# GNN layer kernel: edge loop regrouped to two edge groups per trip, with generator-based node stages, paired partial-sum flushes, and new prefetch distances and bounds

A Trainium2 kernel in Tile, reviewed for correctness before it was run.

## The reference

~~~python
import numpy as np
import jax
import jax.numpy as jnp
def _softmax(x, axis=-1):
    return jax.nn.softmax(x, axis=axis)
def _gelu(x):
    return jax.nn.gelu(x, approximate=True)
def _silu(x):
    return jax.nn.silu(x)
def _sigmoid(x):
    return jax.nn.sigmoid(x)
def _layernorm(x, axis=-1, eps=1e-05):
    m = jnp.mean(x, axis=axis, keepdims=True)
    v = jnp.var(x, axis=axis, keepdims=True)
    return (x - m) / jnp.sqrt(v + eps)
def _scatter_add(tgt, idx, src, axis=0):
    return tgt.at[idx].add(src)
def _segment_sum(src, seg, n):
    return jax.ops.segment_sum(src, seg, n)
kernel_name = 'mk_gnn_resnorm_d1_gnn_r8_42d599'
def setup_inputs(seed: int=0):
    np.random.seed(seed)
    _w = jnp.asarray
    def _rec_inputs():
        import jax
        import jax.numpy as jnp
        _gk = jax.random.key(seed)
        x = -0.000202 + 1 * jax.random.normal(jax.random.fold_in(_gk, 1), (6250, 128), jnp.float32)
        src = jax.random.randint(jax.random.fold_in(_gk, 2), (100000,), 0, 6250, jnp.int32)
        dst = jnp.minimum((6250 * jax.random.uniform(jax.random.fold_in(_gk, 3), (100000,)) ** 2.0).astype(jnp.int32), 49999)
        _o = jnp.argsort(dst, stable=True)
        src = src[_o]
        dst = dst[_o]
        return (x, src, dst)
    x, src, dst = _rec_inputs()
    def _L0_gnn_setup():
        import jax, jax.numpy as jnp
        import numpy as np
        N_NODES = 6250
        N_EDGES = 100000
        NODE_DIM = 128
        HIDDEN = 256
        def _glorot(key, shape):
            fan_in, fan_out = (shape[0], shape[1])
            lim = np.sqrt(6.0 / (fan_in + fan_out)).astype(np.float32)
            return jax.random.uniform(key, shape, jnp.float32, -lim, lim)
        key = jax.random.key(seed)
        ks = jax.random.split(key, 12)
        node_features = jax.random.normal(ks[0], (N_NODES, NODE_DIM), jnp.float32)
        edge_index = jax.random.randint(ks[1], (2, N_EDGES), 0, N_NODES, jnp.int64)
        return {'node_features': node_features, 'edge_index': edge_index, 'Wm1': _glorot(ks[2], (2 * NODE_DIM, HIDDEN)), 'bm1': jnp.zeros((HIDDEN,), jnp.float32), 'Wm2': _glorot(ks[3], (HIDDEN, HIDDEN)), 'bm2': jnp.zeros((HIDDEN,), jnp.float32), 'Wm3': _glorot(ks[4], (HIDDEN, NODE_DIM)), 'bm3': jnp.zeros((NODE_DIM,), jnp.float32), 'Wn1': _glorot(ks[5], (2 * NODE_DIM, HIDDEN)), 'bn1': jnp.zeros((HIDDEN,), jnp.float32), 'Wn2': _glorot(ks[6], (HIDDEN, NODE_DIM)), 'bn2': jnp.zeros((NODE_DIM,), jnp.float32)}
    _L0_gnn_all = _L0_gnn_setup()
    _L0_gnn_in = {k: v for k, v in _L0_gnn_all.items() if k in ('Wm1', 'bm1', 'Wm2', 'bm2', 'Wm3', 'bm3', 'Wn1', 'bn1', 'Wn2', 'bn2')}
    del _L0_gnn_all
    return {'x': x, 'src': src, 'dst': dst, 'L0_gnn_Wm1': _L0_gnn_in['Wm1'], 'L0_gnn_bm1': _L0_gnn_in['bm1'], 'L0_gnn_Wm2': _L0_gnn_in['Wm2'], 'L0_gnn_bm2': _L0_gnn_in['bm2'], 'L0_gnn_Wm3': _L0_gnn_in['Wm3'], 'L0_gnn_bm3': _L0_gnn_in['bm3'], 'L0_gnn_Wn1': _L0_gnn_in['Wn1'], 'L0_gnn_bn1': _L0_gnn_in['bn1'], 'L0_gnn_Wn2': _L0_gnn_in['Wn2'], 'L0_gnn_bn2': _L0_gnn_in['bn2']}
def reference(x, src, dst, L0_gnn_Wm1, L0_gnn_bm1, L0_gnn_Wm2, L0_gnn_bm2, L0_gnn_Wm3, L0_gnn_bm3, L0_gnn_Wn1, L0_gnn_bn1, L0_gnn_Wn2, L0_gnn_bn2):
    import jax
    import jax.numpy as jnp
    def _L0_gnn_ref(node_features, edge_index, Wm1, bm1, Wm2, bm2, Wm3, bm3, Wn1, bn1, Wn2, bn2):
        import jax, jax.numpy as jnp
        import numpy as np
        N_NODES = 6250
        N_EDGES = 100000
        NODE_DIM = 128
        HIDDEN = 256
        def _glorot(key, shape):
            fan_in, fan_out = (shape[0], shape[1])
            lim = np.sqrt(6.0 / (fan_in + fan_out)).astype(np.float32)
            return jax.random.uniform(key, shape, jnp.float32, -lim, lim)
        num_nodes = node_features.shape[0]
        row, col = (edge_index[0], edge_index[1])
        msg_in = jnp.concatenate([node_features[row], node_features[col]], axis=-1)
        h = jax.nn.relu(msg_in @ Wm1 + bm1)
        h = jax.nn.relu(h @ Wm2 + bm2)
        messages = h @ Wm3 + bm3
        agg = jax.ops.segment_sum(messages, col, num_segments=num_nodes)
        count = jax.ops.segment_sum(jnp.ones((messages.shape[0],), messages.dtype), col, num_segments=num_nodes)
        agg = agg / jnp.clip(count, 1.0)[:, None]
        node_in = jnp.concatenate([node_features, agg], axis=-1)
        upd = jax.nn.relu(node_in @ Wn1 + bn1) @ Wn2 + bn2
        return node_features + upd
    edge_index = jnp.stack([src, dst])
    x = _layernorm(x + _L0_gnn_ref(x, edge_index, L0_gnn_Wm1, L0_gnn_bm1, L0_gnn_Wm2, L0_gnn_bm2, L0_gnn_Wm3, L0_gnn_bm3, L0_gnn_Wn1, L0_gnn_bn1, L0_gnn_Wn2, L0_gnn_bn2), axis=-1)
    return x
_drawn_inputs = setup_inputs
def setup_inputs(seed=0):
    import zlib
    import numpy as np
    out = dict(_drawn_inputs(seed))
    spreads = {'L0_gnn_bm1': (0.0, 0.79),
     'L0_gnn_bm2': (0.0, 0.382),
     'L0_gnn_bm3': (0.0, 0.382),
     'L0_gnn_bn1': (0.0, 0.1),
     'L0_gnn_bn2': (0.0, 0.1)}
    factors = {}
    for name, (base, spread) in spreads.items():
        noise = np.random.default_rng([zlib.crc32(name.encode()), seed]).standard_normal(out[name].shape)
        drawn = base * np.exp(spread * noise) if base else spread * noise
        out[name] = jnp.asarray(drawn.astype(out[name].dtype))
    for name, factor in factors.items():
        out[name] = (out[name] * factor).astype(out[name].dtype)
    return out
~~~

## The kernel before

This version passed the check below.

Parts that the change does not touch are left out, as marked.

~~~python
import math
from contextlib import ExitStack
import concourse.bass as bass
import concourse.tile as tile
from concourse import mybir
from concourse.bass import ds
from concourse.masks import make_identity
from concourse._compat import with_exitstack
F32 = mybir.dt.float32
BF16 = mybir.dt.bfloat16
I32 = mybir.dt.int32
AF = mybir.ActivationFunctionType
ALU = mybir.AluOpType
AX = mybir.AxisListType
ENG = mybir.EngineType
PSUM = bass.MemoryType.PSUM
DRAM = bass.MemoryType.DRAM
P = 128
EPS = 1e-5
NONE = 16384
WN = 32
WB = 21
QUADS = 42
HALVES = 54
PAIRS = 80
XS = 1
B_EARLY = 4
AHEAD = 3
B_FROM = 11
@with_exitstack
def kernel_body(
    ctx: ExitStack,
    tc: tile.TileContext,
    x: bass.AP,
    src: bass.AP,
    dst: bass.AP,
    wm1: bass.AP,
    bm1: bass.AP,
# ... lines 39 to 44 left out
    wn2: bass.AP,
    bn2: bass.AP,
    out: bass.AP,
):
    nc = tc.nc
    N, D = x.shape
    E = src.shape[0]
    H = wm1.shape[1]
    HC = H // P
    GT = 4
    GE = GT * P
    HE = 2 * P
    NG = -(-E // GE)
    NGF = E // GE
    LAST = E - NGF * GE
    LT = -(-LAST // P)
    NT = -(-N // P)
    NTF = N // P
    NPAD = NT * P
    NQ = 2 * WN
    R = NG // 2
    assert D == P and HC == 2 and NG == NGF + 1 and NG == 2 * R and R <= P and NG % 4 == 0
    assert E % 16 == 0 and (N - 1) + N // 16 * WB + WB < NONE
    assert LT == 2 and N < NONE and GT * WN == P and NTF % 4 == 0 and NT == NTF + 1 and B_EARLY % 4 == 0
    assert N - 1 + WB + 1 <= NPAD and 3 * WB + 1 == NQ
    assert QUADS % 2 == 0 and QUADS < HALVES < PAIRS < R
    NACC = N + WN
    wide_of = [GT] * (2 * QUADS) + [2] * (2 * (PAIRS - QUADS)) + [1] * (NG - 2 * PAIRS)
    unit_at, units = [], 0
    for g in range(NG):
        unit_at.append(units)
        units += GT // wide_of[g]
    const = ctx.enter_context(tc.tile_pool(name="const", bufs=1))
    dram = ctx.enter_context(tc.tile_pool(name="dram", bufs=1, space=DRAM))
    srcT = const.tile([P, NG, GT], I32, name="srcT")
    srcX = const.tile([P, 2 * XS, GT], I32, name="srcX")
    srcP = const.tile([P, 4, GT], I32, name="srcP")
    dloc = const.tile([P, NG, GT], F32, name="dloc")
    starts_i = const.tile([WN + 1, NG * GT], I32, name="starts_i")
    tilei, uniti = starts_i[0:1], starts_i[WN:WN + 1]
    morei = const.tile([1, NG], I32, name="morei")
    again_i = const.tile([1, 1], I32, name="again_i")
    x_sb = const.tile([P, NT, D], F32, name="x_sb")
    xT = const.tile([P, NT * P], F32, name="xT")
    acc = const.tile([P, HC + 1, NACC], F32, name="acc")
    atab = dram.tile([NT * P, H], F32, name="atab")
    btab = dram.tile([NPAD, 3, H], BF16, name="btab")
    reltab = dram.tile([2, NG, HE], BF16, name="reltab")
    dpad = dram.tile([NG * GE], I32, name="dpad")
    basetab = dram.tile([NG * GT], F32, name="basetab")
    ident = const.tile([P, P], F32, name="ident")
    make_identity(nc, ident)
    iota_n = const.tile([P, 1, WN], F32, name="iota_n")
    nc.gpsimd.iota(iota_n, pattern=[[0, 1], [1, WN]], base=0, channel_multiplier=0,
                   allow_small_or_imprecise_dtypes=True)
    iota_b = const.tile([P, 1, WN], F32, name="iota_b")
    nc.vector.tensor_copy(iota_b, iota_n)
    nc.vector.memset(iota_b[:, :, WB:], 4.0 * NONE)
    row_i = const.tile([P, 1], I32, name="row_i")
    nc.gpsimd.iota(row_i, pattern=[[0, 1]], base=0, channel_multiplier=1)
    in_pairs = const.tile([R, 1], F32, name="in_pairs")
    in_quads = const.tile([R, 1], F32, name="in_quads")
    in_halves = const.tile([R, 1], F32, name="in_halves")
    for t, n in ((in_pairs, PAIRS), (in_quads, QUADS), (in_halves, HALVES)):
        nc.vector.tensor_scalar(t, row_i[:R], float(n), None, op0=ALU.is_lt)
    NB = 2 * P
    pieces = [(n0, min(n0 + NB, N)) for n0 in range(0, N, NB)]
    def due_row(n1):
        u = math.sqrt(n1 / N)
        return math.ceil((u + 5.5 * math.sqrt(u * (1 - u) / E)) * E / (2 * GE))
    due = [min(due_row(n1), R) for _, n1 in pieces]
    ended = const.tile([R, 1], F32, name="ended")
    nc.vector.memset(ended, 0.0)
    made = const.tile([R, 1], F32, name="made")
    nc.vector.tensor_scalar(made, row_i[:R], float(P), float(-WB - 1), op0=ALU.mult, op1=ALU.add)
    nc.vector.tensor_scalar(made, made, float(B_EARLY * P - WB - 1), float(N - 1), op0=ALU.max, op1=ALU.min)
    p_i = const.tile([P, 1], I32, name="p_i")
    for h in range(2):
        nc.gpsimd.iota(p_i[h * NQ:(h + 1) * NQ, :], pattern=[[0, 1]], base=0, channel_multiplier=1)
    nc.vector.tensor_scalar(p_i, p_i, 43.0, None, op0=ALU.mult)
    nc.vector.tensor_scalar(p_i, p_i, 7, None, op0=ALU.logical_shift_right)
    iota_p = const.tile([P, 1], F32, name="iota_p")
    past = const.tile([P, 1], F32, name="past")
    nc.vector.tensor_copy(iota_p, p_i)
    nc.vector.tensor_scalar(past, iota_p, float(WB), 4.0 * NONE, op0=ALU.is_ge, op1=ALU.mult)
    nc.vector.tensor_add(iota_p, iota_p, past)
    row_of = const.tile([P, 1], F32, name="row_of")
    nc.vector.tensor_copy(row_of, row_i)
    for r in due:
        if r < R:
            nc.vector.scalar_tensor_tensor(ended, row_of[:R], float(r), ended, op0=ALU.is_ge, op1=ALU.add)
    nc.vector.tensor_scalar(ended, ended, float(NB), None, op0=ALU.mult)
    ones3 = const.tile([WN, P], BF16, name="ones3")
    nc.vector.tensor_scalar(ones3, row_of[:WN].to_broadcast([WN, P]), 3.0, None, op0=ALU.is_lt)
    term_of = const.tile([WN, 3], F32, name="term_of")
    for k in range(3):
        nc.vector.tensor_scalar(term_of[:, k:k + 1], row_of[:WN], float(k), None, op0=ALU.is_equal)
    eps = const.tile([P, 1], F32, name="eps")
    nc.vector.memset(eps, EPS)
    zero = const.tile([P, 1], F32, name="zero")
    nc.vector.memset(zero, 0.0)
    def load_rows(eng, t, edges):
        row = 2 * GE
        full = E // row // 16 * 16
        eng.dma_start(t[:full, :], edges[: full * row].rearrange("(r e) -> r e", e=row))
        for r in range(full, R):
            n = min(row, E - r * row)
            eng.dma_start(t[r:r + 1, :n], edges[r * row:r * row + n].rearrange("(r e) -> r e", r=1))
    w1 = const.tile([P, 2, H], F32, name="w1")
    w2 = const.tile([P, HC, H], F32, name="w2")
    w3 = const.tile([P, HC, D], F32, name="w3")
    b1 = const.tile([P, HC], F32, name="b1")
    b2 = const.tile([P, HC], F32, name="b2")
    nb2 = const.tile([P, 1, H], F32, name="nb2")
    b3 = const.tile([P, 1], F32, name="b3")
    b23 = const.tile([P, 1], F32, name="b23")
    bu1 = const.tile([P, HC], F32, name="bu1")
    wu1 = const.tile([P, 2, H], F32, name="wu1")
    wu2 = const.tile([P, HC, D], F32, name="wu2")
    bu2t = const.tile([WN, 1, D], BF16, name="bu2t")
    x_flat = x_sb.rearrange("p t d -> p (t d)")
    NH = GT * (H + 1)
    h2s = [x_flat[:, k * NH:(k + 1) * NH].rearrange("p (j h) -> p j h", j=GT) for k in range(4)]
    SPARE = 4 * NH
    WAIT = 3
    assert SPARE + 2 * 3 * H + 2 * H <= NT * P
    b_rows = x_flat[:, SPARE:SPARE + 2 * 3 * H].bitcast(BF16).rearrange("p (t c h) -> p t c h", t=4, c=3)
    b_rest = x_flat[:, SPARE + 2 * 3 * H:SPARE + 2 * 3 * H + 2 * H].rearrange("p (t h) -> p t h", t=2)
    assert 2 * 4 * NB <= NT * P - SPARE
    def node_part(k, at, n):
        at = SPARE + k % 2 * 4 * NB + at * NB
        return x_flat[:, at:at + n * NB]
    acc_flat = acc.rearrange("p c n -> p (c n)")
    def scratch(at, n, p=P):
        return acc_flat[:p, at:at + n]
    x_rows = [scratch(g * GE, GE).rearrange("p (j d) -> p j d", j=GT) for g in range(2 * XS)]
    x_turned = [scratch((2 * XS + k) * GE, GE) for k in range(2)]
    assert (XS + 1) * 2 * GE <= NACC
    def b_terms(t0, pbt, bt, rest):
        m = min(2, NT - t0)
        i = t0 % 4
        terms = bt[:, i:i + m]
        nc.scalar.copy(terms[:, :, 0], pbt[:, :m])
        nc.vector.tensor_sub(rest[:, :m], pbt[:, :m], terms[:, :, 0])
        nc.scalar.copy(terms[:, :, 1], rest[:, :m])
        nc.vector.tensor_sub(terms[:, :, 2], rest[:, :m], terms[:, :, 1])
        if i + m == 4 or t0 + m == NT:
            n0 = (t0 - i) * P
            nc.sync.dma_start(btab[n0:n0 + (i + m) * P].rearrange("(p i) c h -> p i c h", p=P), bt[:, :i + m])
    edge = ExitStack()
    ld = edge.enter_context(tc.tile_pool(name="ld", bufs=4, side="right"))
    with tc.tile_pool(name="prep", bufs=1) as prep, tc.tile_pool(name="pp", bufs=3, space=PSUM) as pp, tc.tile_pool(
        name="pb", bufs=5, space=PSUM
    ) as pb:
        AT = 2 * NACC
        src_i, dst_i = (scratch(AT + k * 2 * GE, 2 * GE, R).bitcast(I32) for k in range(2))
        real, src_f, rel = (scratch(AT + k * 2 * GE, 2 * GE, R) for k in (2, 3, 4))
        dst_f = scratch(AT + 5 * 2 * GE, 2 * GE, R).rearrange("r (s e) -> r s e", s=2)
        assert AT + 6 * 2 * GE <= 3 * NACC
        tail = E // (2 * GE) // 16 * 16
        HEAD = 2 * XS * GT
        src_h = prep.tile([HEAD, P], I32, name="src_h")
        src_hf = prep.tile([HEAD, P], F32, name="src_hf")
        nc.vector.memset(src_i[tail:, :], 0)
        nc.vector.memset(dst_i[tail:, :], NONE)
        with tc.high_priority():
            nc.sync.dma_start(src_h, src[:HEAD * P].rearrange("(c p) -> c p", p=P))
# ... lines 212 to 217 left out
            for n in (4, 8, 8, 8, 8, 8):
                n = min(n, NTF - t)
                nc.sync.dma_start(x_sb[:, t:t + n, :].rearrange("p (b i) d -> p b i d", i=4),
                                  xb[:, t // 4:(t + n) // 4])
                t += n
                if t == 16:
                    load_rows(nc.sync, dst_i, dst)
                elif t == 32:
                    load_rows(nc.sync, src_i, src)
            assert t == NTF
            nc.sync.dma_start(x_sb[:N - NTF * P, NTF, :], x[NTF * P:, :])
        with nc.allow_non_contiguous_dma(reason="a bias, one value a partition"):
            nc.scalar.dma_start(b1, bm1.rearrange("(c p) -> p c", p=P))
        nc.sync.dma_start(nb2[:, 0, :], bm2.rearrange("(o h) -> o h", o=1).to_broadcast([P, H]))
        nc.sync.dma_start(w2, wm2.rearrange("(k p) h -> p k h", p=P))
        nc.vector.memset(xT[:, N:], 0.0)
        RT = 2 * GT
        lm = prep.tile([R, RT], F32, name="lm")
        least = lm
        most = prep.tile([R, RT], F32, name="most")
        span_i = prep.tile([R, RT], I32, name="span_i")
        more = prep.tile([R, 2, RT], F32, name="more")
        offs = prep.tile([R, 2, RT], F32, name="offs")
        first_of = prep.tile([R, RT], F32, name="first_of")
        worst = prep.tile([R, 2, 2], F32, name="worst")
        ints = prep.tile([R, RT + 2], I32, name="ints")
        def by_tile(ap):
            return ap.rearrange("r (k e) -> r k e", e=P)
        def index_work():
            nc.vector.tensor_reduce(least, by_tile(dst_i), AX.X, ALU.min)
            nc.vector.tensor_scalar(least, least, made, None, op0=ALU.min)
            yield
# ... lines 250 to 320 left out
        BLOCKS = -(-NT // 4)
        def heads():
            ph = pp.tile([P, HEAD], F32, name="ph", tag="pp")
# ... lines 324 to 330 left out
        def products(t0, m, k):
            pbt = pb.tile([P, 2, H], F32, name="pbt")
# ... lines 333 to 335 left out
            return pbt
        def a_table(t0, copy, rows):
            m = min(2, NT - t0)
            copy(rows[:, t0 % 4:t0 % 4 + m], products(t0, m, 0)[:, :m])
        def a_store(t0, rows):
            m = min(4, NT - t0)
            nc.sync.dma_start(atab[t0 * P:(t0 + m) * P, :].rearrange("(p i) h -> p i h", p=P), rows[:, :m])
        def turn(t0):
            m = min(4, NT - t0)
            pt = pp.tile([P, 4, P], F32, name="pt", tag="pp")
# ... lines 346 to 350 left out
        def columns(s):
            ps = pp.tile([P, GT, R], F32, name="ps", tag="pp")
            pd = pp.tile([P, GT, R], F32, name="pd", tag="pp")
# ... lines 354 to 362 left out
        for i in range(BLOCKS):
            tiles = range(4 * i, min(4 * i + 4, NT), 2)
            rows = ld.tile([P, GT, H], F32, name="rows")
# ... lines 366 to 379 left out
        for t0 in range(0, B_EARLY, 2):
            b_terms(t0, products(t0, 2, 1), b_rows, b_rest)
    def late_loads():
        nc.sync.dma_start(w3, wm3.rearrange("(k p) h -> p k h", p=P))
        nc.sync.dma_start(wu1, wn1.rearrange("(k p) h -> p k h", p=P))
# ... lines 385 to 389 left out
    with edge, tc.tile_pool(name="wk", bufs=2) as wk, tc.tile_pool(
        name="p1", bufs=2, space=PSUM
    ) as p1, tc.tile_pool(name="p2", bufs=4, space=PSUM) as p2:
        h2s.append(wk.tile([P, GT, H + 1], F32, name="h2_more", bufs=1))
        for t in h2s:
            nc.vector.memset(t[:, :, H:], 1.0)
        def bank():
            return p2.tile([P, 2, H], F32, name="bank")
        def flat_bank():
            return bank().rearrange("p t h -> p (t h)")
        def gather(idx):
            ag = ld.tile([P, GT, H], F32, name="rows")
# ... lines 402 to 407 left out
        def fetch(firsts, nk):
            bw = ld.tile([P, 2, H], BF16, name="terms", bufs=6)
# ... lines 410 to 413 left out
        def places(q):
            rb = ld.tile([P, 4, HE], BF16, name="places", bufs=2)
# ... lines 416 to 419 left out
        def hot_rows(rb):
            oht = wk.tile([P, 2, HE], BF16, name="oht")
            nc.vector.tensor_scalar(oht, rb, iota_p, None, op0=ALU.is_equal)
            return oht
        def hot_nodes(dl, ng, iota):
            oh = wk.tile([P, 2, GT, WN], F32, name="oh", bufs=6)
# ... lines 426 to 429 left out
            return oh
        def x_turn(g):
            px, xt = flat_bank(), x_turned[g % 2]
            for j in range(GT):
# ... lines 434 to 436 left out
        def first_layer(ag, bw, oht, nt, nk, xt=None):
            nh = nt // 2
            ph = p1.tile([P, 2, HC, HE], F32, name="ph")
# ... lines 440 to 457 left out
            h1 = wk.tile([P, HC, GE], F32, name="h1", bufs=3)
# ... lines 459 to 461 left out
            return h1
        def second_layer(h1, h2, nt):
            for j0 in range(0, nt, 2):
                ph2 = bank()
                for j in range(j0, j0 + 2):
                    for c in range(HC):
                        nc.tensor.matmul(ph2[:, j - j0, :], h1[:, c, j * P:(j + 1) * P],
                                         w2[:, c, :], start=(c == 0), stop=(c == HC - 1))
                nc.vector.tensor_tensor(h2[:, j0:j0 + 2, :H], ph2, nb2.to_broadcast([P, 2, H]), op=ALU.max)
        def sums(banks):
            pgs = []
            for windows in banks:
                pg = flat_bank()
                for t in range(max(map(len, windows))):
                    for w, tiles in enumerate(windows):
                        oh, h2 = tiles[t]
                        nc.tensor.matmul(pg[w * WN:(w + 1) * WN, :H + 1], oh, h2, start=(t == 0),
                                         stop=(t == len(tiles) - 1), skip_group_check=True)
                pgs.append(pg)
            return pgs
        def part_of(pgs, nts):
            part = wk.tile([P, 2, H + 1], F32, name="part", bufs=1)
            for i, (pg, nt) in enumerate(zip(pgs, nts)):
                nc.scalar.copy(part[:nt * WN, i], pg[:nt * WN, :H + 1])
            return part
        def turned(part, nts):
            pts = [flat_bank()[:, :2 * (HC + 1) * NQ].rearrange("p (g c q) -> p g c q", g=2, q=NQ) for _ in range(2)]
            for i, nt in enumerate(nts):
                for c in range(HC + 1):
                    for h in range(nt // 2):
                        rows = (part[halves[h], i, c * P:(c + 1) * P] if c < HC
                                else part[halves[h], i, H:].to_broadcast([NQ, P]))
                        nc.tensor.matmul(pts[h][:, i, c, :], rows, ident[halves[h], halves[h]], is_transpose=True,
                                         start=True, stop=True, skip_group_check=True)
            return pts
        def add_up(pts, firsts, nts):
            for h in range(2):
                for i in range(len(nts)):
                    for j in range(2 * h, min(2 * h + 2, nts[i])):
                        window = acc[:, :, ds(firsts[i][j], WN)]
                        k = j % 2 * WN
                        nc.vector.tensor_add(window, window, pts[h][:, i, :, k:k + WN])
        def load_bases(ap, n, engine):
            _, firsts = nc.values_load_multi_w_load_instructions(
                ap[:, :n], engines=(engine,), min_val=0, max_val=N - 1,
                skip_runtime_bounds_check_because="the least of a window's destinations, or that "
                "and further windows, held to the nodes")
            return list(firsts)
        NP = NG // 2
        NTS = [GT if g < NGF else LT for g in range(NG)]
        st = {}
        def nk_of(g):
            return 1 if g < 2 * HALVES else 2
        def make_hot(p):
            ohts[p] = hot_rows(rels[p // 2][:, 2 * (p % 2):2 * (p % 2) + 2])
            ohs[p] = hot_nodes(dloc[:, 2 * p:2 * p + 2, :].rearrange("p g j -> p (g j)"), 2, iota_n)
        def units_of(g):
            q, n = g // 2, wide_of[g]
            tiles = [(ohs[q][:, g % 2, j, :], h2s[g % len(h2s)][:, j, :]) for j in range(NTS[g])]
            return [tiles[j:j + n] for j in range(0, NTS[g], n)]
        PIECE = -(-NACC // 8)
        clears = [acc[:, c, k * PIECE:min((k + 1) * PIECE, NACC)] for c in reversed(range(HC + 1)) for k in range(8)]
        def clear(n):
            for k in range(n):
                if k % 2:
                    nc.scalar.copy(clears[0], zero.to_broadcast(list(clears[0].shape)))
                else:
                    nc.vector.memset(clears[0], 0.0)
                clears.pop(0)
        def shape_of(k):
            w = pieces[k][1] - pieces[k][0]
            n = max(1, w // P)
            return w, n, w // n
        def strided(ap, k):
            w, n, r = shape_of(k)
            return ap.rearrange("p (n i) -> p i n", i=n)
        def x_of(k):
            n0, n1 = pieces[k]
            if n1 - n0 < NB:
                return xT[:, n0:n1]
            at = n0 // (2 * NB) * 2 * NB
            half = slice((n0 - at) // 4, (n0 - at) // 4 + P // 2)
            return xT[:, at:at + 2 * NB].rearrange("p (j i n) -> p i n j", j=2, i=2)[:, :, half]
        def rows_of(tab, k):
            n0, n1 = pieces[k]
            return tab[n0:n1, :].rearrange("(p i) d -> p i d", i=shape_of(k)[1])
        def node_sums(k):
            n0, n1 = pieces[k]
            w, n, r = shape_of(k)
            xr = wk.tile([P, 2, D], F32, name="xr")
            nc.sync.dma_start(xr[:r, :n], rows_of(x, k))
            pmt = flat_bank()
            for c in range(HC):
                nc.tensor.matmul(pmt[:, :w], w3[:, c, :], acc[:, c, n0:n1], start=(c == 0), stop=(c == HC - 1))
            agg, rc = node_part(k, 0, 1)[:, :w], node_part(k, 1, 1)[:, :w]
            nc.vector.tensor_scalar_max(rc, acc[:, HC, n0:n1], 1.0)
            nc.vector.reciprocal(rc, rc)
            by_i = agg.rearrange("p (i n) -> p i n", i=n)
            nc.vector.scalar_tensor_tensor(by_i, strided(acc[:, HC, n0:n1], k), b23, strided(pmt[:, :w], k),
                                           op0=ALU.mult, op1=ALU.add)
            nc.vector.tensor_mul(by_i, by_i, strided(rc, k))
            return agg, xr
        def node_hidden(k, agg, xr):
            w, n, r = shape_of(k)
            put = bank()
            for c in range(HC):
                here = put[:, c, :w]
                if n == 2:
                    here = here.rearrange("p (i n j) -> p i n j", i=2, j=2)
                nc.tensor.matmul(here, wu1[:, 0, c * P:(c + 1) * P], x_of(k), start=(c == 0), stop=False,
                                 skip_group_check=True)
            u = node_part(k, 2, 2).rearrange("p (c n) -> p c n", c=HC)
            for c in range(HC):
                nc.tensor.matmul(put[:, c, :w], wu1[:, 1, c * P:(c + 1) * P], agg, start=False, stop=True,
                                 skip_group_check=True)
            for c in range(HC):
                nc.scalar.activation(u[:, c, :w], put[:, c, :w], AF.Relu, bias=bu1[:, c:c + 1])
            return u, xr
        def node_rows(k, u, xr):
            w, n, r = shape_of(k)
            pot = flat_bank().rearrange("p (i d) -> p i d", d=D)
            nc.tensor.matmul(pot[:r, :n], ones3[:, :r], bu2t.to_broadcast([WN, n, D]), start=True, stop=False,
                             skip_group_check=True)
            for i in range(n):
                for c in range(HC):
                    nc.tensor.matmul(pot[:r, i, :], u[:, c, i * P:i * P + r], wu2[:, c, :],
                                     start=False, stop=(c == HC - 1), skip_group_check=True)
            y = wk.tile([P, 2, D], F32, name="y")
            nc.vector.scalar_tensor_tensor(y[:r, :n], xr[:r, :n], 2.0, pot[:r, :n], op0=ALU.mult, op1=ALU.add)
            stats = wk.tile([P, 2, 6], F32, name="stats")
            mv = wk.tile([P, 2, 2], F32, name="mv")
            for i in range(n):
                nc.vector.bn_stats(stats[:r, i, :], y[:r, i, :])
                nc.vector.bn_aggr(mv[:r, i, :], stats[:r, i, :])
            sd = wk.tile([P, 2], F32, name="sd")
            nc.scalar.activation(sd[:r, :n], mv[:r, :n, 1], AF.Sqrt, bias=eps[:r])
            rs = wk.tile([P, 2], F32, name="rs")
            nc.vector.reciprocal(rs[:r, :n], sd[:r, :n])
            sh = wk.tile([P, 2], F32, name="sh")
            nc.vector.scalar_tensor_tensor(sh[:r, :n], mv[:r, :n, 0], -1.0, rs[:r, :n], op0=ALU.mult, op1=ALU.mult)
            for i in range(n):
                nc.scalar.activation(y[:r, i, :], y[:r, i, :], AF.Identity, bias=sh[:r, i:i + 1], scale=rs[:r, i:i + 1])
            return y
        def node_store(k, y):
            w, n, r = shape_of(k)
            nc.sync.dma_start(rows_of(out, k), y[:r, :n, :])
        def sources(g):
            return srcP[:, g % 4, :] if g > AHEAD else srcT[:, g, :]
        ohs, ohts, rels, jobs = {}, {}, {}, {}
        for g in range(0, 2 * QUADS, 4):
            jobs[g + 3 + WAIT] = range(g, g + 4)
        for g in range(2 * QUADS, 2 * PAIRS, 2):
            jobs[g + 1 + WAIT] = range(g, g + 2)
        for g in range(2 * PAIRS, NG):
            jobs[g + WAIT] = [g]
        B_STEPS = B_FROM + 2 * (NT - B_EARLY) + 2
        added = {g: at + 1 for at, gs in jobs.items() for g in gs}
        begins, step = {}, B_STEPS
        for k, r in enumerate(due):
            step = max(step, max(added[g] for g in range(min(2 * r, NG))))
            begins[step] = k
            step += 2
        assert max(begins) < NG + 5
        hidden, ended_rows, stores = None, None, None
        turning = None
        rels[0] = places(0)
        xts = {0: x_turn(0)}
        make_hot(0)
        for i in range(NG + 10):
            if i == 20:
                late_loads()
                none = wk.tile([16, (NG * GE - E) // 16 + 1], I32, name="none", bufs=1)
                nc.vector.memset(none, NONE)
                nc.sync.dma_start(dpad[E - 16:].rearrange("(p e) -> p e", p=16), none)
                nc.sync.dma_start(dpad[:E].rearrange("(p e) -> p e", p=16), dst.rearrange("(p e) -> p e", p=16))
                bu2 = wk.tile([WN, D], F32, name="bu2", bufs=1)
                bu2_terms = wk.tile([WN, 3, D], BF16, name="bu2_terms", bufs=1)
                nc.sync.dma_start(bu2, bn2.rearrange("(o h) -> o h", o=1).to_broadcast([WN, D]))
            if i < NG:
                bw = fetch(load_bases(tilei[0:1, i * GT:(i + 1) * GT], NTS[i], ENG.SP), nk_of(i))
                if i % 4 == 0 and i + 4 < NG:
                    rels[i // 4 + 1] = places(i // 4 + 1)
                st[i] = dict(bw=bw, ag=gather(sources(i)) if i >= 2 * XS else None)
            g = i - 2
            if g < 0:
                continue
            if turning:
                part, gs, nw = turning
                firsts = load_bases(uniti[0:1, unit_at[gs[0]]:unit_at[gs[0]] + nw], nw, ENG.DVE)
                add_up(turned(part, [nw]), [firsts], [nw])
                turning = None
            if g < NG:
                s = st[g]
                s["h1"] = first_layer(s.pop("ag"), s.pop("bw"), ohts[g // 2][:, g % 2], NTS[g], nk_of(g),
                                      xts.pop(g, None))
                if g + 1 < 2 * XS:
                    xts[g + 1] = x_turn(g + 1)
                if g % 2 == 0 and g + 2 < NG:
                    make_hot(g // 2 + 1)
            if AHEAD < g + AHEAD < NG:
                nc.scalar.copy(srcP[:, (g + AHEAD) % 4, :], srcT[:, g + AHEAD, :])
            if g in jobs:
                gs = jobs.pop(g)
                units_now = [w for k in gs for w in units_of(k)]
                turning = part_of(sums([units_now]), [len(units_now)]), gs, len(units_now)
            if 0 <= g - 1 < NG:
                second_layer(st.pop(g - 1)["h1"], h2s[(g - 1) % len(h2s)], NTS[g - 1])
            if stores:
                node_store(*stores)
            stores = ended_rows and (ended_rows[0], node_rows(*ended_rows))
            ended_rows = hidden and (hidden[0], *node_hidden(*hidden))
            hidden = None
            if g in begins:
                hidden = begins[g], *node_sums(begins[g])
            if g < 6:
                clear(4)
            t0 = B_EARLY + (g - B_FROM) // 2
            if g >= B_FROM and (g - B_FROM) % 4 == 0 and t0 < NT:
                pbt = bank()
                for a in range(min(2, NT - t0)):
                    nc.tensor.matmul(pbt[:, a, :], xT[:, (t0 + a) * P:(t0 + a + 1) * P], w1[:, 1, :],
                                     start=True, stop=True)
                b_terms(t0, pbt, b_rows, b_rest)
            if g == 60:
                most_more = wk.tile([1, 1], F32, name="most_more", bufs=1)
                nc.vector.tensor_reduce(most_more, morei, AX.X, ALU.max)
                nc.vector.tensor_scalar(again_i, most_more, 1.0, None, op0=ALU.min)
                pb3 = bank().rearrange("p t h -> p (t h)")[:, :1]
                for c in range(HC):
                    nc.tensor.matmul(pb3, w3[:, c, :], b2[:, c:c + 1], start=(c == 0), stop=(c == HC - 1))
                nc.vector.tensor_add(b23, b3, pb3)
                for c in range(3):
                    nc.vector.tensor_copy(bu2_terms[:, c], bu2)
                    nc.vector.tensor_sub(bu2, bu2, bu2_terms[:, c])
                nc.vector.tensor_scalar(bu2t[:, 0], bu2_terms[:, 0], term_of[:, :1], None, op0=ALU.mult)
                for c in (1, 2):
                    nc.vector.scalar_tensor_tensor(bu2t[:, 0], bu2_terms[:, c], term_of[:, c:c + 1], bu2t[:, 0],
                                                   op0=ALU.mult, op1=ALU.add)
        assert not st and not jobs and not turning and not clears and not xts
        assert not hidden and not ended_rows and not stores
        turns.close()
        order.close()
        dpad_row = dpad.rearrange("(o e) -> o e", o=1)
        again = nc.values_load(
            again_i[0:1, 0:1], min_val=0, max_val=1,
            skip_runtime_bounds_check_because="0 or 1, by its computation")
        with tc.For_i(0, again, 1):
            with tc.For_i(0, NG, 1) as g:
                more = nc.values_load(
                    morei[0:1, ds(g, 1)], min_val=0, max_val=N // 16,
                    skip_runtime_bounds_check_because="the difference of two nodes over 16")
                dcol = wk.tile([P, GT], I32, name="dcol", bufs=1)
                bcol = wk.tile([P, GT], F32, name="bcol", bufs=1)
                dl = wk.tile([P, GT], F32, name="dl", bufs=1)
                db = wk.tile([P, HE], I32, name="db", bufs=1)
                with nc.allow_non_contiguous_dma(reason="a destination a partition"):
                    nc.sync.dma_start(dcol, dpad[ds(g * GE, GE)].rearrange("(j p) -> p j", p=P))
                for h, half in enumerate(halves):
                    nc.sync.dma_start(db[half], dpad_row[:, ds(g * GE + h * HE, HE)].to_broadcast([NQ, HE]))
                nc.sync.dma_start(bcol, basetab.rearrange("(o t) -> o t", o=1)[:, ds(g * GT, GT)].to_broadcast([P, GT]))
                nc.vector.tensor_sub(dl, dcol, bcol)
                with tc.For_i(0, more, 1):
                    idx = wk.tile([P, GT], I32, name="idx")
                    nc.vector.tensor_copy(idx, srcT[:, ds(g, 1), :].rearrange("p o j -> p (o j)"))
                    pbc = wk.tile([P, 2], F32, name="pbc")
                    for h, half in enumerate(halves):
                        nc.vector.tensor_scalar(pbc[half], bcol[half, 2 * h:2 * h + 2], iota_p[half], None, op0=ALU.add)
                    ti = wk.tile([1, GT], I32, name="ti")
                    nc.vector.tensor_scalar_min(ti, tilei[0:1, ds(g * GT, GT)], float(N - 1))
                    ag, bw = gather(idx), fetch(load_bases(ti, GT, ENG.SP), 2)
                    oht = wk.tile([P, 2, HE], BF16, name="oht")
                    for k in range(2):
                        nc.vector.tensor_scalar(oht[:, 0, k * P:(k + 1) * P], db[:, k * P:(k + 1) * P], pbc[:, k:k + 1],
                                                None, op0=ALU.is_equal)
                    oh = hot_nodes(dl, 1, iota_b)
                    h1 = first_layer(ag, bw, oht[:, 0], GT, 2)
                    second_layer(h1, h2s[0], GT)
                    part = part_of(sums([[[(oh[:, 0, j, :], h2s[0][:, j, :])] for j in range(GT)]]), [GT])
                    add_up(turned(part, [GT]), [load_bases(ti, GT, ENG.DVE)], [GT])
                    for t, by in ((tilei[0:1, ds(g * GT, GT)], float(WB)), (bcol, float(WB)), (dl, -float(WB))):
                        nc.vector.tensor_scalar(t, t, by, None, op0=ALU.add)
            for k in range(len(pieces)):
                node_store(k, node_rows(k, *node_hidden(k, *node_sums(k))))
_INS = ['x', 'src', 'dst', 'L0_gnn_Wm1', 'L0_gnn_bm1', 'L0_gnn_Wm2', 'L0_gnn_bm2', 'L0_gnn_Wm3',
        'L0_gnn_bm3', 'L0_gnn_Wn1', 'L0_gnn_bn1', 'L0_gnn_Wn2', 'L0_gnn_bn2']
_OUTS = [((6250, 128), 'float32')]
def kernel(**inputs):
    import numpy as _np
    import concourse.bacc as _bacc
    import concourse.tile as _tile
    from concourse import mybir as _mybir
    from concourse.bass_utils import run_bass_kernel_spmd as _run
    nc = _bacc.Bacc("TRN2", target_bir_lowering=False, num_devices=1)
    arrays, args = {}, []
    for name in _INS:
        a = _np.ascontiguousarray(inputs[name])
        arrays[f"in_{name}_dram"] = a
        args.append(nc.dram_tensor(f"in_{name}_dram", a.shape, _mybir.dt.from_np(a.dtype), kind="ExternalInput").ap())
    for i, (shape, dtype) in enumerate(_OUTS):
        dt = _mybir.dt.from_np(_np.dtype(dtype))
        args.append(nc.dram_tensor(f"out_{i}_dram", shape, dt, kind="ExternalOutput").ap())
    with _tile.TileContext(nc) as tc:
        kernel_body(tc, *args)
    r = _run(nc, [arrays], core_ids=[0])
    got = tuple(r.results[0][f"out_{i}_dram"] for i in range(len(_OUTS)))
    return got[0]
~~~

## The change

The edge loop now advances two groups of 512 edges per trip. B-table terms are fetched four groups ahead and gathers are issued right after the first layers that precede them. The final groups are flushed two at a time, through two PSUM banks and one `part` tile. The node update becomes one generator, `node_stage`, advanced one stage per step, so that its vector and scalar work is spread between edge work. The `made` bound and `B_FROM` move to match the earlier fetches.

~~~diff
--- before.py
+++ after.py
@@ -24,10 +24,9 @@
 HALVES = 54
 PAIRS = 80
 XS = 1
 B_EARLY = 4
-AHEAD = 3
-B_FROM = 11
+B_FROM = 10
 @with_exitstack
 def kernel_body(
     ctx: ExitStack,
     tc: tile.TileContext,
@@ -115,9 +114,9 @@
     due = [min(due_row(n1), R) for _, n1 in pieces]
     ended = const.tile([R, 1], F32, name="ended")
     nc.vector.memset(ended, 0.0)
     made = const.tile([R, 1], F32, name="made")
-    nc.vector.tensor_scalar(made, row_i[:R], float(P), float(-WB - 1), op0=ALU.mult, op1=ALU.add)
+    nc.vector.tensor_scalar(made, row_i[:R], float(P), float(-5 * P - WB - 1), op0=ALU.mult, op1=ALU.add)
     nc.vector.tensor_scalar(made, made, float(B_EARLY * P - WB - 1), float(N - 1), op0=ALU.max, op1=ALU.min)
     p_i = const.tile([P, 1], I32, name="p_i")
     for h in range(2):
         nc.gpsimd.iota(p_i[h * NQ:(h + 1) * NQ, :], pattern=[[0, 1]], base=0, channel_multiplier=1)
@@ -165,9 +164,8 @@
     x_flat = x_sb.rearrange("p t d -> p (t d)")
     NH = GT * (H + 1)
     h2s = [x_flat[:, k * NH:(k + 1) * NH].rearrange("p (j h) -> p j h", j=GT) for k in range(4)]
     SPARE = 4 * NH
-    WAIT = 3
     assert SPARE + 2 * 3 * H + 2 * H <= NT * P
     b_rows = x_flat[:, SPARE:SPARE + 2 * 3 * H].bitcast(BF16).rearrange("p (t c h) -> p t c h", t=4, c=3)
     b_rest = x_flat[:, SPARE + 2 * 3 * H:SPARE + 2 * 3 * H + 2 * H].rearrange("p (t h) -> p t h", t=2)
     assert 2 * 4 * NB <= NT * P - SPARE
@@ -544,26 +542,26 @@
             return xT[:, at:at + 2 * NB].rearrange("p (j i n) -> p i n j", j=2, i=2)[:, :, half]
         def rows_of(tab, k):
             n0, n1 = pieces[k]
             return tab[n0:n1, :].rearrange("(p i) d -> p i d", i=shape_of(k)[1])
-        def node_sums(k):
+        def node_stage(k, apart):
             n0, n1 = pieces[k]
             w, n, r = shape_of(k)
             xr = wk.tile([P, 2, D], F32, name="xr")
             nc.sync.dma_start(xr[:r, :n], rows_of(x, k))
+            agg, rc = node_part(k, 0, 1)[:, :w], node_part(k, 1, 1)[:, :w]
+            nc.vector.tensor_scalar_max(rc, acc[:, HC, n0:n1], 1.0)
+            nc.vector.reciprocal(rc, rc)
+            if apart:
+                yield
             pmt = flat_bank()
             for c in range(HC):
                 nc.tensor.matmul(pmt[:, :w], w3[:, c, :], acc[:, c, n0:n1], start=(c == 0), stop=(c == HC - 1))
-            agg, rc = node_part(k, 0, 1)[:, :w], node_part(k, 1, 1)[:, :w]
-            nc.vector.tensor_scalar_max(rc, acc[:, HC, n0:n1], 1.0)
-            nc.vector.reciprocal(rc, rc)
             by_i = agg.rearrange("p (i n) -> p i n", i=n)
             nc.vector.scalar_tensor_tensor(by_i, strided(acc[:, HC, n0:n1], k), b23, strided(pmt[:, :w], k),
                                            op0=ALU.mult, op1=ALU.add)
             nc.vector.tensor_mul(by_i, by_i, strided(rc, k))
-            return agg, xr
-        def node_hidden(k, agg, xr):
-            w, n, r = shape_of(k)
+            yield
             put = bank()
             for c in range(HC):
                 here = put[:, c, :w]
                 if n == 2:
@@ -575,11 +573,9 @@
                 nc.tensor.matmul(put[:, c, :w], wu1[:, 1, c * P:(c + 1) * P], agg, start=False, stop=True,
                                  skip_group_check=True)
             for c in range(HC):
                 nc.scalar.activation(u[:, c, :w], put[:, c, :w], AF.Relu, bias=bu1[:, c:c + 1])
-            return u, xr
-        def node_rows(k, u, xr):
-            w, n, r = shape_of(k)
+            yield
             pot = flat_bank().rearrange("p (i d) -> p i d", d=D)
             nc.tensor.matmul(pot[:r, :n], ones3[:, :r], bu2t.to_broadcast([WN, n, D]), start=True, stop=False,
                              skip_group_check=True)
             for i in range(n):
@@ -594,112 +590,124 @@
                 nc.vector.bn_stats(stats[:r, i, :], y[:r, i, :])
                 nc.vector.bn_aggr(mv[:r, i, :], stats[:r, i, :])
             sd = wk.tile([P, 2], F32, name="sd")
             nc.scalar.activation(sd[:r, :n], mv[:r, :n, 1], AF.Sqrt, bias=eps[:r])
+            if apart:
+                yield
             rs = wk.tile([P, 2], F32, name="rs")
             nc.vector.reciprocal(rs[:r, :n], sd[:r, :n])
             sh = wk.tile([P, 2], F32, name="sh")
             nc.vector.scalar_tensor_tensor(sh[:r, :n], mv[:r, :n, 0], -1.0, rs[:r, :n], op0=ALU.mult, op1=ALU.mult)
             for i in range(n):
                 nc.scalar.activation(y[:r, i, :], y[:r, i, :], AF.Identity, bias=sh[:r, i:i + 1], scale=rs[:r, i:i + 1])
-            return y
-        def node_store(k, y):
-            w, n, r = shape_of(k)
+            yield
             nc.sync.dma_start(rows_of(out, k), y[:r, :n, :])
         def sources(g):
-            return srcP[:, g % 4, :] if g > AHEAD else srcT[:, g, :]
+            return srcP[:, g % 4, :] if g == 4 or (g > 4 and g % 2) else srcT[:, g, :]
+        def pace(g):
+            return srcP[:, g % 4, :], srcT[:, g, :]
         ohs, ohts, rels, jobs = {}, {}, {}, {}
         for g in range(0, 2 * QUADS, 4):
-            jobs[g + 3 + WAIT] = range(g, g + 4)
-        for g in range(2 * QUADS, 2 * PAIRS, 2):
-            jobs[g + 1 + WAIT] = range(g, g + 2)
-        for g in range(2 * PAIRS, NG):
-            jobs[g + WAIT] = [g]
+            jobs[g + 6] = range(g, g + 4)
+        for g in range(2 * QUADS, NG, 2):
+            jobs[g + 4] = range(g, g + 2)
         B_STEPS = B_FROM + 2 * (NT - B_EARLY) + 2
-        added = {g: at + 1 for at, gs in jobs.items() for g in gs}
+        added = {g: at + 2 for at, gs in jobs.items() for g in gs}
         begins, step = {}, B_STEPS
         for k, r in enumerate(due):
             step = max(step, max(added[g] for g in range(min(2 * r, NG))))
             begins[step] = k
             step += 2
-        assert max(begins) < NG + 5
-        hidden, ended_rows, stores = None, None, None
+        assert max(begins) < NG + 7
+        nodes, terms, rows = [], {}, {}
+        def late_weights():
+            late_loads()
+            none = wk.tile([16, (NG * GE - E) // 16 + 1], I32, name="none", bufs=1)
+            nc.vector.memset(none, NONE)
+            nc.sync.dma_start(dpad[E - 16:].rearrange("(p e) -> p e", p=16), none)
+            nc.sync.dma_start(dpad[:E].rearrange("(p e) -> p e", p=16), dst.rearrange("(p e) -> p e", p=16))
+            nc.sync.dma_start(bu2, bn2.rearrange("(o h) -> o h", o=1).to_broadcast([WN, D]))
+        def made_weights():
+            most_more = wk.tile([1, 1], F32, name="most_more", bufs=1)
+            nc.vector.tensor_reduce(most_more, morei, AX.X, ALU.max)
+            nc.vector.tensor_scalar(again_i, most_more, 1.0, None, op0=ALU.min)
+            pb3 = bank().rearrange("p t h -> p (t h)")[:, :1]
+            for c in range(HC):
+                nc.tensor.matmul(pb3, w3[:, c, :], b2[:, c:c + 1], start=(c == 0), stop=(c == HC - 1))
+            nc.vector.tensor_add(b23, b3, pb3)
+            for c in range(3):
+                nc.vector.tensor_copy(bu2_terms[:, c], bu2)
+                nc.vector.tensor_sub(bu2, bu2, bu2_terms[:, c])
+            nc.vector.tensor_scalar(bu2t[:, 0], bu2_terms[:, 0], term_of[:, :1], None, op0=ALU.mult)
+            for c in (1, 2):
+                nc.vector.scalar_tensor_tensor(bu2t[:, 0], bu2_terms[:, c], term_of[:, c:c + 1], bu2t[:, 0],
+                                               op0=ALU.mult, op1=ALU.add)
         turning = None
         rels[0] = places(0)
         xts = {0: x_turn(0)}
         make_hot(0)
-        for i in range(NG + 10):
-            if i == 20:
-                late_loads()
-                none = wk.tile([16, (NG * GE - E) // 16 + 1], I32, name="none", bufs=1)
-                nc.vector.memset(none, NONE)
-                nc.sync.dma_start(dpad[E - 16:].rearrange("(p e) -> p e", p=16), none)
-                nc.sync.dma_start(dpad[:E].rearrange("(p e) -> p e", p=16), dst.rearrange("(p e) -> p e", p=16))
-                bu2 = wk.tile([WN, D], F32, name="bu2", bufs=1)
-                bu2_terms = wk.tile([WN, 3, D], BF16, name="bu2_terms", bufs=1)
-                nc.sync.dma_start(bu2, bn2.rearrange("(o h) -> o h", o=1).to_broadcast([WN, D]))
-            if i < NG:
-                bw = fetch(load_bases(tilei[0:1, i * GT:(i + 1) * GT], NTS[i], ENG.SP), nk_of(i))
-                if i % 4 == 0 and i + 4 < NG:
-                    rels[i // 4 + 1] = places(i // 4 + 1)
-                st[i] = dict(bw=bw, ag=gather(sources(i)) if i >= 2 * XS else None)
-            g = i - 2
+        for g in range(-4, NG + 14, 2):
+            for i in range(g + 4, min(g + 6, NG)):
+                terms[i] = fetch(load_bases(tilei[0:1, i * GT:(i + 1) * GT], NTS[i], ENG.SP), nk_of(i))
+            if g < -2:
+                continue
+            if (g + 2) % 4 == 0 and g + 6 < NG:
+                rels[(g + 6) // 4] = places((g + 6) // 4)
             if g < 0:
                 continue
             if turning:
-                part, gs, nw = turning
-                firsts = load_bases(uniti[0:1, unit_at[gs[0]]:unit_at[gs[0]] + nw], nw, ENG.DVE)
-                add_up(turned(part, [nw]), [firsts], [nw])
+                part, gs, nws = turning
+                firsts = [load_bases(uniti[0:1, unit_at[k]:unit_at[k] + n], n, ENG.DVE) for k, n in zip(gs, nws)]
+                add_up(turned(part, nws), firsts, nws)
                 turning = None
-            if g < NG:
-                s = st[g]
-                s["h1"] = first_layer(s.pop("ag"), s.pop("bw"), ohts[g // 2][:, g % 2], NTS[g], nk_of(g),
-                                      xts.pop(g, None))
-                if g + 1 < 2 * XS:
-                    xts[g + 1] = x_turn(g + 1)
-                if g % 2 == 0 and g + 2 < NG:
-                    make_hot(g // 2 + 1)
-            if AHEAD < g + AHEAD < NG:
-                nc.scalar.copy(srcP[:, (g + AHEAD) % 4, :], srcT[:, g + AHEAD, :])
+            for k in range(g, min(g + 2, NG)):
+                s = st[k] = {}
+                s["h1"] = first_layer(rows.pop(k, None), terms.pop(k), ohts[k // 2][:, k % 2], NTS[k], nk_of(k),
+                                      xts.pop(k, None))
+                if k + 1 < 2 * XS:
+                    xts[k + 1] = x_turn(k + 1)
+                if k == 2:
+                    nc.scalar.copy(*pace(5))
+            for k in range(max(g + 2, 2 * XS), min(g + 4, NG)):
+                rows[k] = gather(sources(k))
+            if g + 2 < NG:
+                make_hot(g // 2 + 1)
             if g in jobs:
                 gs = jobs.pop(g)
-                units_now = [w for k in gs for w in units_of(k)]
-                turning = part_of(sums([units_now]), [len(units_now)]), gs, len(units_now)
-            if 0 <= g - 1 < NG:
-                second_layer(st.pop(g - 1)["h1"], h2s[(g - 1) % len(h2s)], NTS[g - 1])
-            if stores:
-                node_store(*stores)
-            stores = ended_rows and (ended_rows[0], node_rows(*ended_rows))
-            ended_rows = hidden and (hidden[0], *node_hidden(*hidden))
-            hidden = None
-            if g in begins:
-                hidden = begins[g], *node_sums(begins[g])
+                if gs[0] < 2 * PAIRS:
+                    gs = [gs]
+                else:
+                    gs = [[k] for k in gs]
+                units_now = [[w for k in ks for w in units_of(k)] for ks in gs]
+                nws = [len(u) for u in units_now]
+                turning = part_of(sums(units_now), nws), [ks[0] for ks in gs], nws
+            for k in (g, g + 1):
+                if 0 <= k - 1 < NG:
+                    second_layer(st.pop(k - 1)["h1"], h2s[(k - 1) % len(h2s)], NTS[k - 1])
+                if k % 2 == 0 and 2 <= k and k + 5 < NG:
+                    nc.vector.tensor_copy(*pace(k + 5))
+                if k == 1:
+                    nc.vector.tensor_copy(*pace(4))
+                if k in begins:
+                    nodes.append(node_stage(begins[k], begins[k] + 2 < len(pieces)))
+                nodes = [stage for stage in nodes if next(stage, nodes) is not nodes]
             if g < 6:
-                clear(4)
+                clear(8)
             t0 = B_EARLY + (g - B_FROM) // 2
             if g >= B_FROM and (g - B_FROM) % 4 == 0 and t0 < NT:
                 pbt = bank()
                 for a in range(min(2, NT - t0)):
                     nc.tensor.matmul(pbt[:, a, :], xT[:, (t0 + a) * P:(t0 + a + 1) * P], w1[:, 1, :],
                                      start=True, stop=True)
                 b_terms(t0, pbt, b_rows, b_rest)
+            if g == 18:
+                bu2 = wk.tile([WN, D], F32, name="bu2", bufs=1)
+                bu2_terms = wk.tile([WN, 3, D], BF16, name="bu2_terms", bufs=1)
+                late_weights()
             if g == 60:
-                most_more = wk.tile([1, 1], F32, name="most_more", bufs=1)
-                nc.vector.tensor_reduce(most_more, morei, AX.X, ALU.max)
-                nc.vector.tensor_scalar(again_i, most_more, 1.0, None, op0=ALU.min)
-                pb3 = bank().rearrange("p t h -> p (t h)")[:, :1]
-                for c in range(HC):
-                    nc.tensor.matmul(pb3, w3[:, c, :], b2[:, c:c + 1], start=(c == 0), stop=(c == HC - 1))
-                nc.vector.tensor_add(b23, b3, pb3)
-                for c in range(3):
-                    nc.vector.tensor_copy(bu2_terms[:, c], bu2)
-                    nc.vector.tensor_sub(bu2, bu2, bu2_terms[:, c])
-                nc.vector.tensor_scalar(bu2t[:, 0], bu2_terms[:, 0], term_of[:, :1], None, op0=ALU.mult)
-                for c in (1, 2):
-                    nc.vector.scalar_tensor_tensor(bu2t[:, 0], bu2_terms[:, c], term_of[:, c:c + 1], bu2t[:, 0],
-                                                   op0=ALU.mult, op1=ALU.add)
-        assert not st and not jobs and not turning and not clears and not xts
-        assert not hidden and not ended_rows and not stores
+                made_weights()
+        assert not st and not jobs and not turning and not clears and not xts and not terms and not rows
+        assert not nodes
         turns.close()
         order.close()
         dpad_row = dpad.rearrange("(o e) -> o e", o=1)
         again = nc.values_load(
@@ -740,9 +748,10 @@
                     add_up(turned(part, [GT]), [load_bases(ti, GT, ENG.DVE)], [GT])
                     for t, by in ((tilei[0:1, ds(g * GT, GT)], float(WB)), (bcol, float(WB)), (dl, -float(WB))):
                         nc.vector.tensor_scalar(t, t, by, None, op0=ALU.add)
             for k in range(len(pieces)):
-                node_store(k, node_rows(k, *node_hidden(k, *node_sums(k))))
+                for _ in node_stage(k, False):
+                    pass
 _INS = ['x', 'src', 'dst', 'L0_gnn_Wm1', 'L0_gnn_bm1', 'L0_gnn_Wm2', 'L0_gnn_bm2', 'L0_gnn_Wm3',
         'L0_gnn_bm3', 'L0_gnn_Wn1', 'L0_gnn_bn1', 'L0_gnn_Wn2', 'L0_gnn_bn2']
 _OUTS = [((6250, 128), 'float32')]
 def kernel(**inputs):
~~~

## The check

The check is the build for the chip, then a run in the instruction-level simulator with its race detector on. The run must end, and the outputs must be finite and agree with the reference within bounds. The ways it can end:

A. it passes
B. a data race: two accesses to the same memory (SBUF, PSUM or DRAM) that nothing orders, a PSUM bank conflict among them
C. a semaphore race: a wait that different increments can meet, or an increment or clear that is not ordered with a wait and can change what the wait sees
D. deadlock or hang: instructions wait on each other for ever, whether the build finds the cycle, the simulator stops, or the run times out
E. NaN or inf turns up in an output or on the way
F. wrong values: finite, but they differ from the reference by more than the check allows
G. a read of memory that was never written or still holds another tile's data, or an access out of bounds
H. the build refuses the kernel: no space, an operand or instruction that the hardware rules do not allow, or a check of the builder such as low-precision accumulation
I. the chip stops the program with an error

## The review, before the run

Sizes: NG=196, R=98, NT=49, 25 pieces. Trips run over g = -4, -2, …, 208.

**B table before its fetch (least trusted place).** `fetch` reads `btab` at a data-dependent row. Only program order and `made` guarantee that the row has been stored.
- Groups 2r and 2r+1 are fetched at the start of trip 2r-4. Stores up to trip 2r-6 therefore count.
- With `B_FROM = 10`, tiles 4j..4j+3 are stored at g = 8j+6. Tiles below 4·floor((r-6)/4)+4 are then stored, which is at least r-5 in the worst case.
- The new bound `-5 * P - WB - 1` keeps the last row read at (r-5)·128-1, so tiles below r-5 are needed. It fits exactly.
- At r=10, tile 4 is needed; it was stored at trip 14 and the fetch is at trip 16. Tile 48 is stored at g=98 and first needed at r=54, whose predecessor trip is 102.
- With these inputs the destinations grow like 0.655r², so the clamp does not bind.

**Slots, in program order.**
- `terms` (6): groups g..g+5 are live after the fetch, exactly six.
- `rows` (4): two are live.
- `places` (2): `rels[2]` is written at g=2, after the last use of `rels[0]` at g=0.
- `oht` (2): at most two.
- `oh` (6): at quad job t=g+6, pairs g/2..g/2+4 are live, five.
- `h1` (3): groups g-1, g and g+1, exactly three.
- `part` (1): made at trip t and consumed by `turned` at the start of t+2, before the next `part_of`.

**h2 ring of five.** A quad job runs at g+6, before that trip's `second_layer` calls. Results up to g+4 exist, so g..g+4 fill five distinct buffers and none is overwritten. Pair jobs at g+4 hold three. The last job, 198, needs group 195, written in trip 196.

**PSUM.** `p1` takes four banks and `p2` four. `sums` holds at most two banks, `turned` holds two, and no bank stays live across a `yield`. Two groups in `turned` use 2·3·64=384 of 512 columns. Nothing accumulates there, so each transpose clearing the bank's bits does no harm.

**Last job.** `nws` is [4, 2]. Only 64 rows of the second half of `part` are written, and `range(nt // 2)` reads only those. `add_up` skips the absent windows.

**Source indices.** `sources` uses `srcP` for 4 and for odd g ≥ 5.
- Group 4 is copied at k=1.
- Group 5 is copied on ScalarE at k=2, ahead of its gather in the same trip.
- Group k+5 is copied at each even k from 2 to 190, one trip before its gather. Group 195 is included.

**Node stages.** `added = at + 2` matches `add_up` at the next trip's start. Begins are even and at least two apart.
- An apart node lasts steps s..s+5. Its `node_part` region is last read at s+3, and piece k+2 writes it no earlier than s+4.
- `xr`, `y`, `mv` and `sd` need two slots at most. The shorter last two pieces still allocate in order.
- The last begin is 200, and its store is at step 203, inside the loop.
- `next(stage, nodes) is not nodes` drops only exhausted generators, because `nodes` stays bound to the old list while the comprehension runs.

**Other reuse.** `clear(8)` at g=0, 2 and 4 empties all 24 pieces before the first `add_up` at g=8. The plane holding `x_turned` is cleared at g=4, after its reads at g=0. `b_rows` is last used at g=98, and nodes take that space from 102.

**Numerics.** The arithmetic is unchanged; only its placement moves. The int32 copies hold values below 2^24.

**What remains.** The vector engine now holds eight window bases at once instead of four. The omitted lines could mention `AHEAD` or `WAIT`, though nothing shown does.

Chances: A 87%, B 2%, C 1%, D 2%, E 1%, F 2%, G 2%, H 2%, I 1%.
Forecast: A

## The result

The version passed the check. It also gave the right result on a Trainium2 chip.

## An earlier try

An earlier version of this change read memory that it had not written, or went out of bounds:

~~~text
RuntimeError: Attempt to read data for sbuf tensor srcP_62 (id: 8) accessed memory that's uninitialized
~~~

From that version to this one:

~~~diff
--- before.py
+++ after.py
@@ -612,19 +612,19 @@
             jobs[g + 4] = range(g, g + 2)
         B_STEPS = B_FROM + 2 * (NT - B_EARLY) + 2
         added = {g: at + 2 for at, gs in jobs.items() for g in gs}
         begins, step = {}, B_STEPS
         for k, r in enumerate(due):
             step = max(step, max(added[g] for g in range(min(2 * r, NG))))
             begins[step] = k
             step += 2
         assert max(begins) < NG + 7
-        nodes, terms = [], {}
+        nodes, terms, rows = [], {}, {}
         def late_weights():
             late_loads()
             none = wk.tile([16, (NG * GE - E) // 16 + 1], I32, name="none", bufs=1)
             nc.vector.memset(none, NONE)
             nc.sync.dma_start(dpad[E - 16:].rearrange("(p e) -> p e", p=16), none)
             nc.sync.dma_start(dpad[:E].rearrange("(p e) -> p e", p=16), dst.rearrange("(p e) -> p e", p=16))
             nc.sync.dma_start(bu2, bn2.rearrange("(o h) -> o h", o=1).to_broadcast([WN, D]))
         def made_weights():
             most_more = wk.tile([1, 1], F32, name="most_more", bufs=1)
@@ -646,35 +646,35 @@
         xts = {0: x_turn(0)}
         make_hot(0)
         for g in range(-4, NG + 14, 2):
             for i in range(g + 4, min(g + 6, NG)):
                 terms[i] = fetch(load_bases(tilei[0:1, i * GT:(i + 1) * GT], NTS[i], ENG.SP), nk_of(i))
             if g < -2:
                 continue
             if (g + 2) % 4 == 0 and g + 6 < NG:
                 rels[(g + 6) // 4] = places((g + 6) // 4)
-            for i in range(g + 2, min(g + 4, NG)):
-                st[i] = dict(ag=gather(sources(i)) if i >= 2 * XS else None)
             if g < 0:
                 continue
             if turning:
                 part, gs, nws = turning
                 firsts = [load_bases(uniti[0:1, unit_at[k]:unit_at[k] + n], n, ENG.DVE) for k, n in zip(gs, nws)]
                 add_up(turned(part, nws), firsts, nws)
                 turning = None
             for k in range(g, min(g + 2, NG)):
-                s = st[k]
-                s["h1"] = first_layer(s.pop("ag"), terms.pop(k), ohts[k // 2][:, k % 2], NTS[k], nk_of(k),
+                s = st[k] = {}
+                s["h1"] = first_layer(rows.pop(k, None), terms.pop(k), ohts[k // 2][:, k % 2], NTS[k], nk_of(k),
                                       xts.pop(k, None))
                 if k + 1 < 2 * XS:
                     xts[k + 1] = x_turn(k + 1)
                 if k == 2:
                     nc.scalar.copy(*pace(5))
+            for k in range(max(g + 2, 2 * XS), min(g + 4, NG)):
+                rows[k] = gather(sources(k))
             if g + 2 < NG:
                 make_hot(g // 2 + 1)
             if g in jobs:
                 gs = jobs.pop(g)
                 if gs[0] < 2 * PAIRS:
                     gs = [gs]
                 else:
                     gs = [[k] for k in gs]
                 units_now = [[w for k in ks for w in units_of(k)] for ks in gs]
@@ -699,19 +699,19 @@
                     nc.tensor.matmul(pbt[:, a, :], xT[:, (t0 + a) * P:(t0 + a + 1) * P], w1[:, 1, :],
                                      start=True, stop=True)
                 b_terms(t0, pbt, b_rows, b_rest)
             if g == 18:
                 bu2 = wk.tile([WN, D], F32, name="bu2", bufs=1)
                 bu2_terms = wk.tile([WN, 3, D], BF16, name="bu2_terms", bufs=1)
                 late_weights()
             if g == 60:
                 made_weights()
-        assert not st and not jobs and not turning and not clears and not xts and not terms
+        assert not st and not jobs and not turning and not clears and not xts and not terms and not rows
         assert not nodes
         turns.close()
         order.close()
         dpad_row = dpad.rearrange("(o e) -> o e", o=1)
         again = nc.values_load(
             again_i[0:1, 0:1], min_val=0, max_val=1,
             skip_runtime_bounds_check_because="0 or 1, by its computation")
         with tc.For_i(0, again, 1):
             with tc.For_i(0, NG, 1) as g:
~~~

## Which parts matter

Each of these was run through the same check:

- the change without its part at lines 28 to 119 (from `AHEAD = 3`) of the kernel before: produced NaN or inf ("NonfiniteError: btab_71 has 256 nan elements, 1.5625%")

## Why

**The source indices, which an earlier try got wrong.** `sources` takes group 5 from `srcP`, slot 5 % 4 = 1. That slot is first filled by `nc.scalar.copy(*pace(5))`, which runs at `k == 2`, in the first-layer loop of trip g = 2.

In the earlier try the gathers for g+2 and g+3 stood near the top of the trip. Trip 2 therefore gathered groups 4 and 5 before that copy. Group 4 was safe, because `nc.vector.tensor_copy(*pace(4))` had run in trip 0. Group 5 read an unwritten slot, which fits the message about `srcP_62`. The message does not name the slot; counting the code does.

The passing version gathers in `for k in range(max(g + 2, 2 * XS), min(g + 4, NG))`, after the first layers. The copy for 5 now precedes its gather. From group 7 on, `pace(k + 5)` at even k writes one trip before the gather, so those groups were safe in both versions. Tile orders a read after a write that the code puts earlier; it cannot supply a write that comes later.

**`B_FROM`, which the run with a part left out tests.** The new loop visits only even g. The B-table block asks for `(g - B_FROM) % 4 == 0`. With the old value 11, g - 11 is odd, so the block never runs and only the first `B_EARLY` = 4 tiles, rows 0 to 511, are stored. With 10 it runs at g = 10, 14, …, 98.

That run ended in 256 NaN values of a read of `btab`, 1.5625 %. This is one part in 64, a read of 16384 values, or 64 rows of H = 256. With `3 * WB + 1 == NQ`, the 64th row would be the first term of node first + 21. One bad row then fits a window starting at 491, which touches node 512, the first one unstored. Most of `fetch` is among the omitted lines, so this reading is an inference.

**The `made` bound.** The omitted part also held the wider margin `-5 * P`, so that run does not separate the two. Counting does, for these inputs. Destinations grow like 0.655 r², so a start of 491 comes near r = 27. There the old bound allows 3434 and the new one 2794, and neither binds.

The new margin is still what the schedule needs in general. Groups 2r and 2r+1 are fetched at trip 2r-4, when at least r-5 tiles are stored, and the bound ends the reads at row 128(r-5)-1. Data that would exercise it were not run.

**The h2 ring.** A quad job for groups g to g+3 runs at trip g+6, before that trip's `second_layer` calls. Trip g+4 finished h2 of g+3 and g+4, so the five buffers hold exactly g to g+4. Moving the job below `second_layer`, or one trip later, would let group g+5 overwrite group g. Those results would be finite and wrong (not run).

**Sums before node work.** A job at trip `at` reaches `acc` through `add_up` at the start of trip `at + 2`, and `added` is now `at + 2`. With the old `at + 1`, a piece could begin at step at+1, which lies inside trip `at`, before its last sums (not run).

**Node buffers.** An apart node last reads its `node_part` area at step s+3. The next piece of the same parity begins at s+4 or later. The last begin is 200 and its store comes at step 203; the loop goes on to 209.

**PSUM.** `sums` gives each window its own 32-partition block of a bank. The trainium skill's page "PSUM — Partial Sum Buffer" states that groups in different quadrants of one bank are independent. Two groups in `turned` take 384 of 512 columns.

**Not settled.** No second draw of inputs is shown. Whether the extra-window loop at the end ran is not shown.

## On a chip

A simulator pass leaves open how the silicon treats several accumulation groups in one PSUM bank, each with its own start flag. The trainium skill's PSUM page says quadrants are independent there and that a mistake gives wrong numbers without an error; the right result reported from a Trainium2 chip agrees, for the inputs used.

## The review in hindsight

The forecast was right. The step that matters most is "Group 5 is copied on ScalarE at k=2, ahead of its gather in the same trip": this is exactly the order that the earlier try had the other way round, and the review took it from the code order inside the trip.

The store schedule "tiles 4j..4j+3 are stored at g = 8j+6" was also worked out correctly, and with it the exact fit of the new bound. The review did not say that the parity of `B_FROM` decides whether any of those stores happen at all under a step of 2. That parity, rather than the clamp, explains the NaN in the run with the part left out, which did fall in the place the review ranked as least trusted. Its own remark that "the clamp does not bind" points the same way.

## What to carry to other kernels

When a loop's step changes from 1 to 2, re-evaluate every modulo and equality test on the loop variable over the values it still takes: a start offset of the wrong parity can silently remove a whole series of writes. When a prefetch moves within a trip, walk the first trips by hand and check that each slot's first write stands before its first read in code order. The first few groups often use special copies, and the steady state does not show their order.
